# A change to a kernel

A Trainium2 kernel in raw Bass. Each change is traced through the code before it is run; then its result is given, and at the end why.

## The inputs

From the reference program:

~~~python
kernel_name = 'mk_xattn_ffn_d2_seqx_r8_d462a8'
~~~

The reference program's inputs, by name, type and shape:

~~~text
x: float32 [16, 128, 128]
ctx_1024: float32 [16, 128, 128]
L0_xattn_WQ: float32 [128, 128]
L0_xattn_WK: float32 [128, 128]
L0_xattn_WV: float32 [128, 128]
L0_xattn_WO: float32 [128, 128]
L0_xattn_bO: float32 [128]
L0_ffn_rw1: float32 [128, 128]
L0_ffn_rb1: float32 [128]
L0_ffn_rw2: float32 [128, 8]
L0_ffn_rb2: float32 [8]
L0_ffn_ew1: float32 [8, 128, 256]
L0_ffn_eb1: float32 [8, 256]
L0_ffn_ew2: float32 [8, 256, 128]
L0_ffn_eb2: float32 [8, 128]
L1_xattn_Wq: float32 [128, 128]
L1_xattn_bq: float32 [128]
L1_xattn_Wk: float32 [128, 128]
L1_xattn_bk: float32 [128]
L1_xattn_Wv: float32 [128, 128]
L1_xattn_bv: float32 [128]
L1_xattn_Wo: float32 [128, 128]
L1_xattn_bo: float32 [128]
L1_ffn_sim_matrix: float32 [128, 16]
L1_ffn_gates: float32 [16]
L1_ffn_q_proj: float32 [16, 128, 128]
L1_ffn_k_proj: float32 [16, 128, 128]
L1_ffn_v_proj: float32 [16, 128, 128]
L1_ffn_o_proj: float32 [16, 128, 128]
~~~

## The kernel

This version passes the check below. Parts that the changes do not touch are left out, as marked.

~~~python
import concourse.bass as bass
from concourse import mybir
from contextlib import ExitStack
import numpy as np
F32, F32R, BF16 = mybir.dt.float32, mybir.dt.float32r, mybir.dt.bfloat16
ALU = mybir.AluOpType
ACT = mybir.ActivationFunctionType
AX = mybir.AxisListType
B, S, D = 16, 128, 128
H, HD = 16, 8
KD = 4
QUADS, PER = 4, 4
SLOTS = 32
NEGMAX = 24
E0, H0 = 8, 256
HC = H0 // 128
E1 = 16
G, GT = 4, 4
GW = GT * S
EPS = 1e-5
TINY = 1e-24
SCALE = HD ** -0.5
SCALE1 = D ** -0.5
def r2(ap):
    return ap.bitcast(F32)
class Core:
    def __init__(self, nc, ctx):
        self.nc, self.ctx, self.phases = nc, ctx, 0
        self.bank = [ctx.enter_context(nc.psum_tensor(f"bank{i}", [128, 512], F32)) for i in range(8)]
        self.rooms, self.ew_place, self.proj_place = ExitStack(), ExitStack(), ExitStack()
        self.x = self.sb("x_res", [128, B, D])
    def sb(self, name, shape, dt=F32):
        return self.ctx.enter_context(self.nc.sbuf_tensor(name, shape, dt))
    def room(self):
        self.rooms.close()
        return lambda *what: self.at(self.rooms, *what)
    def at(self, stack, name, shape, dt=F32):
        return stack.enter_context(self.nc.sbuf_tensor(f"{name}_{self.phases}", shape, dt))
    def sem(self, name):
        one = self.nc.alloc_semaphore(name=name)
        self.sems.append(one)
        return one
# ... lines 43 to 49 left out
def chain(eng, sem):
    count = [0]
    def link(ins):
        count[0] += 1
        ins.then_inc(sem, 1)
        eng.wait_ge(sem, count[0])
    return link
PASSED = []
def stand(eng, sem, value):
    eng.wait_ge(sem, value)
    eng.sem_inc(PASSED[-1], 1)
def setup(nc, k, a):
    sb, sem = k.sb, k.sem
    k.ident = sb("ident", [128, 128])
    k.identr = sb("identr", [128, 128], F32R)
    k.identb = sb("identb", [128, 128], BF16)
    k.mask1 = sb("mask1", [128, S])
    k.mask_qk = sb("mask_qk", [128, PER, S], BF16)
    k.ones = sb("ones", [128, 128])
    k.iota = sb("iota", [128, E1])
    k.sel0 = sb("sel0", [128, E0, 128], F32R)
    k.sel1 = sb("sel1", [128, E1, 128], F32R)
    k.mhalf = sb("mhalf", [128, B])
    k.rope = sb("rope", [128, 2, HD])
    k.wq, k.wkv, k.wo, k.bo = [], [], [], []
    everywhere = lambda name: a[name].partition_broadcast(128)
    loads = [(k.x[:], a["x"]), (k.ident[:], a["c_ident"]), (k.mask1[:], a["c_mask"]),
             (k.iota[:], a["c_iota"]), (k.rope[:], a["c_rope"])]
# ... lines 78 to 94 left out
    k.eb2 = sb("eb2", [128, D])
# ... lines 96 to 105 left out
    proj_o = sb("proj_o", [128, E1, 128])
    k.p1 = [k.at(k.proj_place, f"proj{n}", [128, E1, 128]) for n in range(3)] + [proj_o]
    k.ew1 = k.at(k.ew_place, "ew1", [128, E0, H0])
    k.ew2 = k.at(k.ew_place, "ew2", [128, E0, HC, D])
    later = [[(k.rw1[:], a["rw1"]), (k.rb1[:], a["rb1"]), (k.rw2[:], a["rw2"]), (k.rb2[:], everywhere("rb2")),
              (k.ew1[:], a["ew1"]), (k.eb1[:], a["eb1"]), (k.ew2[:], a["ew2"]),
              (k.eb2[0:E0, :], a["eb2"]), (k.eb2[E0:2 * E0, :], a["eb2"]),
              (k.sim[:], a["sim"]), (k.gates[:], everywhere("gates")),
              (k.bq[:], everywhere("bq")), (k.bkv[:, 0:128], everywhere("bk")),
              (k.bkv[:, 128:256], everywhere("bv"))] + own[1],
             [(k.p1[n][:], a[f"proj{n}"]) for n in range(4)]]
    k.weights_in = [nc.alloc_semaphore(name=f"weights_in{n}") for n in range(2)]
    k.weight_loads = [len(group) for group in later]
# ... lines 119 to 124 left out
    with nc.Block() as block:
        @block.sync
        def _(sp):
            for dst, src in loads:
                sp.dma_start(dst, src).then_inc(s_load, 16)
            sp.wait_ge(s_load, 16 * len(loads))
        @block.gpsimd
        def _(pool):
            pool.memset(k.ones[:], 1.0).then_inc(s_pool, 1)
            pool.memset(k.mhalf[:], -0.5).then_inc(s_pool, 1)
            pool.wait_ge(s_pool, 2)
        @block.vector
        def _(dve):
            dve.wait_ge(s_load, 16 * len(loads))
            dve.tensor_copy(k.identr[:], k.ident[:]).then_inc(s_c, 1)
            dve.tensor_copy(k.identb[:], k.ident[:]).then_inc(s_c, 1)
            dve.tensor_copy(k.mask_qk[:], k.mask1[:].unsqueeze(1).broadcast_to([128, PER, S])).then_inc(s_c, 1)
            dve.wait_ge(s_c, 3)
ZEROED = 10
# ... lines 144 to 154 left out
    sb = k.room()
# ... lines 156 to 171 left out
def ffn_room(k, n):
# ... lines 173 to 177 left out
    else:
        k.ew1l = k.at(k.ew_place, "ew1_low", [128, E0, H0], F32R)
        k.ew2l = k.at(k.ew_place, "ew2_low", [128, E0, HC, D], F32R)
    sb = k.room()
    k.tn, k.tT = sb("t", [128, B, D]), sb("tT", [128, B, S])
    k.stat16, k.mv16, k.rstd16 = sb("stat16", [128, B, 6]), sb("mv16", [128, B, 2]), sb("rstd16", [128, B])
    k.wT, k.wpad = sb("wT", [128, B * S], F32R), sb("wpad", [128, B, 128], F32R)
    k.lg, k.ex, k.sel, k.tmp, k.best = (sb(s, [128, B, E1]) for s in ("logits", "ex", "chosen", "tmp", "best"))
    k.top, k.rn = sb("top", [128, 3, B]), sb("rn", [128, 2, B])
    k.hs, k.hw = ([sb(f"{s}{m}", [128, GW]) for m in range(2)] for s in ("hs", "hw"))
    k.zh, k.zl = ([sb(f"{s}{m}", [128, GW], F32R) for m in range(4)] for s in ("z_high", "z_low"))
    k.yT = sb("yT", [128, GW])
    if n:
        k.p1h = [sb(f"proj_high{m}", [128, E1, 128], F32R) for m in range(3)]
        k.oT, k.pT, k.vt, k.probs = (sb(s, [128, GW]) for s in ("oT", "probsT", "v_rows", "probs"))
        k.qkv = [sb(f"qkv{m}", [128, GW]) for m in range(3)]
# ... lines 194 to 197 left out
        k.silu = sb("router_silu", [128, G, GW])
def attention(nc, k, a, n):
# ... lines 200 to 202 left out
    IN, TK, TQ, SC, ST, PV = k.bank[0], k.bank[1], k.bank[2], k.bank[3:5], k.bank[5:7], k.bank[7]
    sem = lambda s: k.sem(f"L{n}_{s}")
    (xn_r, kv_r, kvc_r, xt_r, xtc_r, q_r, qc_r, kpad_r, ktr_r, kd_r, qpad_r, qtr_r, q1_r, vaug_r,
     s_r, max_r, slot_r, rez_r, q2tr_r, q2_r, st_r, exp_r, prob_r, pv_r, pvc_r, otr_r, on_r, ot_r, otc_r, op_r,
     res_r, var_r, rstd_r, kspin_r, khi_r, qspin_r, qhi_r, den_r, slot0_r, stat_r, bias_r, bo_r, qbias_r) = map(sem, (
        "xn", "kv", "kv_copied", "xT", "xT_copied", "q", "q_copied", "kpad", "k_turned", "kd",
        "qpad", "q_turned", "q1", "vaug", "scores", "max", "slots", "rezeroed", "q2_turned", "q2",
        "scoresT", "exp", "probs", "pv", "pv_copied", "pv_turned", "o", "oT", "oT_copied", "outproj",
        "residual", "var", "rstd", "k_spun", "k_high", "q_spun", "q_high", "den", "slot0", "stat",
        "k_bias", "x_bias", "q_bias"))
# ... lines 213 to 219 left out
    def early(b, by=2):
        return isinstance(b, int) and b < by
# ... lines 222 to 229 left out
    def isin(b):
        return not isinstance(b, int) or 0 <= b < B
    with nc.Block() as block:
        @block.sync
        def _(sp):
            def load_ctx(b, par):
                if not early(b):
                    stand(sp, kv_r, b - 1)
                sp.dma_start(k.ctxc[:, par, :], ctxT[:, bass.ds(b * S, S)]).then_inc(ctx_in[par], 16)
            def apart(dst, src, done):
                for j in range(PER):
                    rows = slice(SLOTS * j, SLOTS * (j + 1))
                    sp.dma_start(r2(dst[rows, :, j, :]), r2(src[rows, :, :])).then_inc(done, 16)
            def step(b, m):
                par, p, pp = m % 2, b + 1, 1 - m % 2
                if n == 0 and isinstance(b, int):
                    for dst, src, done in k.load_at.get(b, ()):
                        sp.dma_start(dst, src).then_inc(done, 16)
                if isin(b + 2):
                    load_ctx(b + 2, par)
                if isin(p):
                    stand(sp, kd_r, p + 1)
                    if not early(p):
                        sp.wait_ge(s_r, QUADS * (p - 1))
                    else:
                        sp.wait_ge(kexp_zero[pp], 1)
                    apart(k.kexp[pp], k.kd[(m + 1) % KD], kexp_r[pp])
                if isin(b):
                    stand(sp, q2_r, b + 1)
                    if not early(b):
                        sp.wait_ge(st_r, QUADS * (b - 1))
                    else:
                        sp.wait_ge(q2exp_zero[par], 1)
                    apart(k.q2exp[par], k.q2[par], q2exp_r[par])
            load_ctx(0, 0)
            steps(sp, step)
        @block.gpsimd
        def _(pool):
            def step(b, m):
                par, p, pp, s = m % 2, b + 1, 1 - m % 2, b - 1
                if isin(p + 1):
                    rstd(pool, k, p + 1, par, var_r, rstd_r)
                if isin(s):
                    stand(pool, q2tr_r, s + 1)
                    pool.memset(r2(k.qpad[pp][:, :, NEGMAX:NEGMAX + 2]), 0.0).then_inc(rez_r, 1)
                if isin(b):
                    if not early(b):
                        stand(pool, pv_r, QUADS * (b - 1))
                    heads = lambda t: t.rearrange("p (h d) -> p h d", d=HD)
                    v = heads(k.kvraw[:, par, D:2 * D])
                    if rope:
                        pool.tensor_tensor(k.vaug[par][:, :, 0:HD], v, heads(k.bkv[:, D:2 * D]), ALU.add).then_inc(vaug_r, 1)
                    else:
                        pool.tensor_copy(k.vaug[par][:, :, 0:HD], v).then_inc(vaug_r, 1)
                    pool.wait_ge(xn_r, b + 1)
                    pool.tensor_tensor(tile_of(k.x, b), tile_of(k.x, b), k.bo[n][:], ALU.add).then_inc(bo_r, 1)
                if isin(p):
                    stand(pool, qc_r, p + 1)
                    if isin(s):
                        stand(pool, rez_r, s + 1)
                    src = k.qraw[:, pp, :]
                    if rope:
                        pool.tensor_tensor(src, src, k.bq[:], ALU.add).then_inc(qbias_r, 1)
                        pool.wait_ge(qbias_r, p + 1)
                        src = spin(pool, k, src, 1, qspin_r, 4 * p)
                    split(pool, k.qpad[pp], src, (0, 1), 2, qhi_r, p, qpad_r)
                if isin(s) and n == 0:
                    for q in range(QUADS):
                        stand(pool, exp_r, QUADS * s + q + 1)
                        pool.affine_select(out=k.pt[q][:], in_=k.pt[q][:], compare_op=ALU.is_ge, fill=0.0, base=0,
                                           pattern=[[0, PER], [1, S]], channel_multiplier=-1).then_inc(prob_r, 1)
                if isinstance(b, int) and b == -1:
                    pool.memset(r2(k.q2exp[0][:]), 0.0).then_inc(q2exp_zero[0], 1)
            zero_pads(pool, k, pads_zero)
            rstd(pool, k, 0, 0, var_r, rstd_r)
            steps(pool, step)
# ... lines 306 to 509 left out
def turn(pe, bank, pad, identr, done):
    for q in range(QUADS):
        mm = pe.matmul(bank[:, q * S:q * S + S], pad[:, PER * q:PER * q + PER, :], identr[:], start=True, stop=True)
    mm.then_inc(done, 1)
# ... lines 514 to 535 left out
def tile_of(t, b):
    return t[:, b, :] if isinstance(b, int) else t[:, bass.ds(b, 1), :].rearrange("p a d -> p (a d)")
def rstd(pool, k, b, par, var_r, rstd_r):
    stand(pool, var_r, b + 1)
    pool.tensor_scalar(k.rstd[:, par, :], k.mv[:, par, 1:2], EPS, None, ALU.add).then_inc(rstd_r, 1)
    pool.wait_ge(rstd_r, 2 * b + 1)
    pool.tensor_tensor(k.rstd[:, par, :], k.rstd[:, par, :], k.mhalf[:, 0:1], ALU.pow).then_inc(rstd_r, 1)
# ... lines 543 to 546 left out
def normed(dve, k, b, par, out, rstd_r, xn_r, used, used_at):
# ... lines 548 to 550 left out
    dve.tensor_scalar(out, tile_of(k.x, b), k.mv[:, par, 0:1], k.rstd[:, par, :],
                      ALU.subtract, ALU.mult).then_inc(xn_r, 1)
def after(eng, sem, value):
    if not (isinstance(value, int) and value <= 0):
        eng.wait_ge(sem, value)
def halves(k, n):
    return list(zip(k.p1[0:3], k.p1h, k.p1l)) if n else [(k.ew1, k.ew1h, k.ew1l), (k.ew2, k.ew2h, k.ew2l)]
def route(nc, k, n):
    ffn_room(k, n)
    sem = lambda s: k.sem(f"R{n}_{s}")
    (stat_r, mv_r, rstd_r, pchain_r, chain_r, t_r, kept_r, tt_r, ttc_r, th_r, tl_r, hr_r, hrc_r, lg_r, rn_r, pad_r,
     for_exp, exped, wpad_r, turned, out_r, high_r, low_r, sel_r, sq_r, n2_r, n2c_r, sn_r, gate_r) = map(sem, (
        "stat", "mv", "rstd", "pool_chain", "dve_chain", "t", "x_plus_t", "tT", "tT_out", "tT_high", "tT_low",
        "router_up", "router_silu", "logits", "row_norm", "wpad_zero", "for_exp", "exped", "wpad", "w_turned", "wT",
        "w_high", "w_low", "selectors", "sim_squared", "sim_norm2", "sim_norm2_out", "sim_normed", "gate_exp"))
    E = E1 if n else E0
    TR, HR, LG = k.bank[0:4], (k.bank[4], k.bank[5], k.bank[7]), k.bank[6]
    group = lambda t, g: t[:, g * GT:(g + 1) * GT, :]
    flat = lambda t: t.rearrange("p t s -> p (t s)")
    wide = lambda x: x.unsqueeze(2).broadcast_to([128, B, E])
    lg = k.lg[:, :, 0:E]
    ex, sel, tmp, best = k.ex[:, :, 0:E], k.sel[:, :, 0:E], k.tmp[:, :, 0:E], k.best[:, :, 0:E]
    weights = halves(k, n)
    with nc.Block() as block:
        @block.gpsimd
        def _(pool):
            link = chain(pool, pchain_r)
            for g in range(G):
                r = k.rstd16[:, g * GT:(g + 1) * GT]
                pool.wait_ge(mv_r, GT * (g + 1))
                link(pool.tensor_scalar(r, k.mv16[:, g * GT:(g + 1) * GT, 1], EPS, None, ALU.add))
                pool.tensor_tensor(r, r, k.mhalf[:, 0:GT], ALU.pow).then_inc(rstd_r, 1)
            pool.wait_ge(rstd_r, G)
            var = k.mv16[:, :, 1]
            if n:
                r = k.rn[:, 0, :]
                link(pool.tensor_tensor(r, k.rstd16[:], k.rstd16[:], ALU.mult))
                link(pool.tensor_tensor(r, r, var, ALU.mult))
                link(pool.tensor_scalar(r, r, float(D), TINY, ALU.mult, ALU.max))
                pool.tensor_tensor(r, r, k.mhalf[:], ALU.pow).then_inc(rn_r, 1)
                pool.wait_ge(n2c_r, 1)
                link(pool.tensor_tensor(k.nrm[:, 1, :], k.nrm[:, 0, :], k.mhalf[:, 0:E1], ALU.pow))
                pool.tensor_tensor(k.sn[:], k.sim[:], k.nrm[:, 1, :], ALU.mult).then_inc(sn_r, 1)
            for i, (whole, high, low) in enumerate(weights):
                pool.wait_ge(high_r, i + 1)
                pool.tensor_tensor(low[:], whole[:], r2(high[:]), ALU.subtract).then_inc(low_r, 1)
            if n == 0:
                for g in range(G):
                    pool.wait_ge(th_r, g + 1)
                    pool.tensor_tensor(group(k.tl, g), group(k.tT, g), r2(group(k.th, g)), ALU.subtract).then_inc(tl_r, 1)
        @block.vector
        def _(dve):
            if n:
                dve.wait_ge(k.weights_in[0], 16 * k.weight_loads[0])
                dve.tensor_tensor(k.sq[:], k.sim[:], k.sim[:], ALU.mult).then_inc(sq_r, 1)
            def stats(g):
                for b in range(g * GT, (g + 1) * GT):
                    dve.bn_stats(k.stat16[:, b, :], k.x[:, b, :]).then_inc(stat_r, 1)
                for b in range(g * GT, (g + 1) * GT):
                    dve.wait_ge(stat_r, b + 1)
                    dve.bn_aggr(k.mv16[:, b, :], k.stat16[:, b, :]).then_inc(mv_r, 1)
            def norm(g):
                dve.wait_ge(mv_r, GT * (g + 1))
                dve.wait_ge(rstd_r, g + 1)
                for b in range(g * GT, (g + 1) * GT):
                    dve.tensor_scalar(k.tn[:, b, :], k.x[:, b, :], k.mv16[:, b, 0:1], k.rstd16[:, b:b + 1],
                                      ALU.subtract, ALU.mult).then_inc(t_r, 1)
            stats(0)
            for g in range(1, G):
                stats(g)
                norm(g - 1)
            norm(G - 1)
            dve.memset(r2(k.wpad[:]), 0.0).then_inc(pad_r, 1)
            rows = lambda first: k.ident[:, first:first + E].unsqueeze(2).broadcast_to([128, E, 128])
            SEL = k.sel1 if n else k.sel0
            dve.tensor_tensor(SEL[:], rows(0), rows(E), ALU.add).then_inc(sel_r, 1)
            if n == 0:
                dve.wait_ge(t_r, B)
                for g in range(G):
                    dve.tensor_tensor(group(k.x, g), group(k.x, g), group(k.tn, g), ALU.add).then_inc(kept_r, 1)
            link = chain(dve, chain_r)
            if n:
                dve.wait_ge(n2_r, 1)
                dve.tensor_scalar(k.nrm[:, 0, :], LG[:, 0:E1], TINY, None, ALU.max).then_inc(n2c_r, 1)
                dve.wait_ge(gate_r, 1)
                link(dve.tensor_scalar(k.sig[:], k.sig[:], 1.0, None, ALU.add))
                link(dve.reciprocal(k.sig[:], k.sig[:]))
# ... lines 638 to 660 left out
            if n:
# ... lines 662 to 667 left out
                top = k.rn[:, 1, :]
            dve.tensor_tensor(ex, lg, wide(top), ALU.subtract).then_inc(for_exp, 1)
            dve.wait_ge(exped, 1)
            link(dve.tensor_tensor(ex, ex, sel, ALU.mult))
            link(dve.tensor_reduce(k.rn[:, 1, :], ex, AX.X, ALU.add))
            link(dve.reciprocal(k.rn[:, 1, :], k.rn[:, 1, :]))
            link(dve.tensor_tensor(ex, ex, wide(k.rn[:, 1, :]), ALU.mult))
            dve.wait_ge(pad_r, 1)
            link(dve.tensor_copy(k.wpad[:, :, 0:E], ex))
            dve.tensor_tensor(k.wpad[:, :, E:2 * E], ex, r2(k.wpad[:, :, 0:E]), ALU.subtract).then_inc(wpad_r, 1)
            for g in range(1, G, 2):
                dve.wait_ge(turned, g + 1)
                dve.tensor_copy(k.wT[:, g * GW:(g + 1) * GW], TR[g][:]).then_inc(out_r, 1)
        @block.scalar
        def _(act):
            act.wait_ge(k.weights_in[n], 16 * k.weight_loads[n])
            for whole, high, _ in weights:
                act.activation(high[:], whole[:], ACT.Copy).then_inc(high_r, 1)
            if n:
                act.wait_ge(sq_r, 1)
                act.activation(k.sig[:], k.gates[:], ACT.Exp, scale=-1.0).then_inc(gate_r, 1)
            for g in range(G):
                act.wait_ge(tt_r, GT * (g + 1))
                act.activation(flat(group(k.tT, g)), TR[g][:], ACT.Copy).then_inc(ttc_r, 1)
            if n == 0:
                for g in range(G):
                    act.wait_ge(hr_r, g + 1)
                    act.activation(k.silu[:, g, :], HR[g % 3][:], ACT.Silu, bias=k.rb1[:]).then_inc(hrc_r, 1)
                for g in range(G):
                    act.activation(flat(group(k.th, g)), TR[g][:], ACT.Copy).then_inc(th_r, 1)
            act.wait_ge(for_exp, 1)
            act.activation(ex, ex, ACT.Exp).then_inc(exped, 1)
            for g in range(0, G, 2):
                act.wait_ge(turned, g + 1)
                act.activation(k.wT[:, g * GW:(g + 1) * GW], TR[g][:], ACT.Copy).then_inc(out_r, 1)
        @block.tensor
        def _(pe):
            def logits(g):
                for t in range(GT):
                    b = g * GT + t
                    rows = k.silu[:, g, t * S:(t + 1) * S] if n == 0 else k.tT[:, b, :]
                    pe.wait_ge(hrc_r if n == 0 else ttc_r, g + 1)
                    if n:
                        pe.wait_ge(sn_r, 1)
                    pe.matmul(LG[:, b * E:(b + 1) * E], rows, k.sn[:] if n else k.rw2[:], start=True, stop=True)\
                      .then_inc(lg_r, 1)
            if n:
                pe.wait_ge(sq_r, 1)
                pe.matmul(LG[:, 0:E1], k.ones[:], k.sq[:], start=True, stop=True).then_inc(n2_r, 1)
            for g in range(G):
                for t in range(GT):
                    b = g * GT + t
                    pe.wait_ge(t_r, b + 1)
                    pe.transpose(TR[g][:, t * S:t * S + S], k.tn[:, b, :], k.ident[:]).then_inc(tt_r, 1)
            for g in range(G + 1):
                if n == 0 and g < G:
                    pe.wait_ge(ttc_r, g + 1)
                    after(pe, hrc_r, g - 2)
                    pe.matmul(HR[g % 3][:], k.rw1[:], flat(group(k.tT, g)), start=True, stop=True).then_inc(hr_r, 1)
                if g > 1:
                    logits(g - 2)
            logits(G - 1)
            pe.wait_ge(wpad_r, 1)
            if n == 0:
                pe.wait_ge(th_r, G)
            for g in range(G):
                for t in range(GT):
                    mm = pe.matmul(TR[g][:, t * S:t * S + S], k.wpad[:, g * GT + t, :], k.identr[:],
                                   start=True, stop=True)
                mm.then_inc(turned, 1)
ATTEND_PE, ATTEND_DVE, ATTEND_ACT = (3, 9, 12), (6, 10, 14), (6, 8, 11)
OUT_PE, OUT_AT, ADD_AT = 1, 1, 2
LAST_PE, LAST_DVE = (2, 9, 13), (5, 9)
def three(pe, out, w, x, first, last):
    (wh, wl), (xh, xl) = w, x
    pe.matmul(out, wh, xh, start=first, stop=False)
    pe.matmul(out, wl, xh, start=False, stop=False)
    return pe.matmul(out, wh, xl, start=False, stop=last)
def experts0(nc, k):
    sem = lambda s: k.sem(f"X0_{s}")
    WB, U, Y, T = k.bank[0:2], k.bank[2:4], k.bank[4], k.bank[5]
    wb_r, u_r, silu_r, hw_r, high_r, low_r, down_r, y_r, yc_r, yt_r, res_r = map(sem, (
        "wB", "up", "silu", "weighted", "high", "low", "down", "y", "y_copied", "yT", "residual"))
    N = E0 * HC
    LAG, Z = 4, 4
    def groups(eng, body):
        body(0)
        with eng.Fori(1, G) as g:
            body(g)
        body(G)
    with nc.Block() as block:
        def low(eng, v):
            eng.tensor_tensor(k.zl[v % Z][:], k.hw[v % 2][:], r2(k.zh[v % Z][:]), ALU.subtract).then_inc(low_r, 1)
        @block.gpsimd
        def _(pool):
            with pool.Fori(0, G) as g:
                for v in range(N):
                    u = g * N + v
                    pool.wait_ge(high_r, u + 1)
                    low(pool, v)
        @block.vector
        def _(dve):
            def body(g):
                for v in range(N):
                    u = g * N + v
                    if v == LAG + 4 and not (isinstance(g, int) and g == 0):
                        dve.wait_ge(yt_r, g)
                        xg = k.x[:, bass.ds((g - 1) * GT, GT), :]
                        dve.tensor_tensor(xg, T[:].rearrange("p (t d) -> p t d", d=D), xg, ALU.add).then_inc(res_r, 1)
                    if isinstance(g, int) and g == G:
                        continue
                    e, c = v // HC, v % HC
                    if c == 0:
                        after(dve, wb_r, g * E0 + e + 1)
                    after(dve, silu_r, u + 1)
                    after(dve, low_r, u - 1)
                    dve.tensor_tensor(k.hw[c][:], k.hs[c][:], WB[e % 2][:], ALU.mult).then_inc(hw_r, 1)
            groups(dve, body)
        @block.scalar
        def _(act):
            def body(g):
                def high(u, v):
                    if isinstance(g, int) and u < 0:
                        return
                    act.wait_ge(hw_r, u + 1)
                    after(act, down_r, u + 1 - Z)
                    act.activation(k.zh[v % Z][:], k.hw[v % 2][:], ACT.Copy).then_inc(high_r, 1)
                for v in range(N):
                    u = g * N + v
                    if v == LAG and not (isinstance(g, int) and g == 0):
                        act.wait_ge(y_r, g)
                        act.activation(k.yT[:], Y[:], ACT.Copy).then_inc(yc_r, 1)
                    if not (isinstance(g, int) and g == G):
                        e, c = v // HC, v % HC
                        after(act, u_r, u + 1)
                        after(act, hw_r, u - 1)
                        act.activation(k.hs[c][:], U[c][:], ACT.Silu, bias=k.eb1[:, e, c:c + 1]).then_inc(silu_r, 1)
                    if not (isinstance(g, int) and g == G and v):
                        high(u - 1, (v - 1) % N)
            groups(act, body)
        @block.tensor
        def _(pe):
            def body(g):
                first, end = isinstance(g, int) and g == 0, isinstance(g, int) and g == G
                def down(v, u):
                    e, c = v // HC, v % HC
                    if v == 0:
                        if not first:
                            stand(pe, yc_r, g)
                        pe.matmul(Y[:], k.eb2[0:2 * E0, :], r2(k.wT[0:2 * E0, bass.ds(g * GW, GW)]), start=True, stop=False)
                    pe.wait_ge(low_r, u + 1)
                    three(pe, Y[:], (k.ew2h[:, e, c, :], k.ew2l[:, e, c, :]), (k.zh[v % Z][:], k.zl[v % Z][:]),
                          False, v == N - 1).then_inc(down_r, 1)
                for v in range(N):
                    u = g * N + v
                    e, c = v // HC, v % HC
                    if not end:
                        if c == 0:
                            after(pe, hw_r, u - 2)
                            pe.matmul(WB[e % 2][:], k.sel0[:, e, :], k.wT[:, bass.ds(g * GW, GW)], start=True,
                                      stop=True).then_inc(wb_r, 1)
                        after(pe, silu_r, u - 1)
                        at = slice(c * 128, (c + 1) * 128)
                        three(pe, U[c][:], (k.ew1h[:, e, at], k.ew1l[:, e, at]),
                              (k.th[:, bass.ds(g * GT, GT), :], k.tl[:, bass.ds(g * GT, GT), :]), True, True)\
                            .then_inc(u_r, 1)
                    if v < LAG and not first:
                        down(N - LAG + v, u - LAG)
                        if v == LAG - 1:
                            pe.wait_ge(down_r, g * N)
                            pe.sem_inc(y_r, 1)
                    if v >= LAG and not end:
                        down(v - LAG, u - LAG)
                    if v == LAG + 2 and not first:
                        pe.wait_ge(yc_r, g)
                        after(pe, res_r, g - 1)
                        for t in range(GT):
                            mm = pe.transpose(T[:, t * S:t * S + S], k.yT[:, t * S:t * S + S], k.ident[:])
                        mm.then_inc(yt_r, 1)
            groups(pe, body)
def experts1(nc, k, a):
    sem = lambda s: k.sem(f"X1_{s}")
    QKV, WB, A, M, O = k.bank[0:3], k.bank[3:5], k.bank[5], k.bank[6], k.bank[7]
    (wb_r, z_r, high_r, low_r, used_r, qkvc_r, qkv_r, owb_r, oz_r, oused_r, s_r, max_r, nms_r, exp_r, sum_r, p_r,
     pt_r, ptc_r, vn_r, vnc_r, o_r, oc_r, oT_r, oTc_r, out_r, put_r, sent_r) = map(sem, (
        "qkv_wB", "qkv_z", "qkv_high", "qkv_low", "qkv_used", "qkv_copied", "qkv", "o_wB", "o_z", "o_used", "scores",
        "max", "neg_max", "exp", "sum", "probs", "probsT", "probsT_copied", "v_turned", "v_copied", "o", "o_copied",
        "outT", "outT_copied", "out", "out_put", "sent"))
    N, Z = E1, 4
    with nc.Block() as block:
        @block.sync
        def _(sp):
            with sp.Fori(0, G) as g:
                stand(sp, put_r, g + 1)
                sp.dma_start(a["out"][:, bass.ds(g * GT, GT), :], k.x[:, bass.ds(g * GT, GT), :]).then_inc(sent_r, 16)
            sp.wait_ge(sent_r, 16 * G)
        @block.gpsimd
        def _(pool):
            with pool.Fori(0, G) as g:
                for e in range(N):
                    pool.wait_ge(high_r, g * N + e + 1)
                    pool.tensor_tensor(k.zl[e % Z][:], k.hw[e % 2][:], r2(k.zh[e % Z][:]), ALU.subtract).then_inc(low_r, 1)
        @block.vector
        def _(dve):
            def add(g):
                dve.wait_ge(out_r, g + 1)
                xg = k.x[:, bass.ds(g * GT, GT), :]
                dve.tensor_tensor(xg, A[:].rearrange("p (t d) -> p t d", d=D), xg, ALU.add).then_inc(put_r, 1)
            def attend(g, stage):
                if stage == 0:
                    dve.wait_ge(s_r, g + 1)
                    dve.tensor_reduce(k.nm4[:, 0:GT], A[:].rearrange("p (t s) -> p t s", s=S), AX.X, ALU.max,
                                      negate=True).then_inc(max_r, 1)
                    dve.wait_ge(max_r, g + 1)
                    dve.tensor_scalar(k.nm4[:, 0:GT], k.nm4[:, 0:GT], SCALE1, None, ALU.mult).then_inc(nms_r, 1)
                if stage == 1:
                    dve.wait_ge(exp_r, GT * (g + 1))
                    dve.reciprocal(k.nm4[:, 2 * GT:3 * GT], k.nm4[:, GT:2 * GT]).then_inc(sum_r, 1)
                    dve.wait_ge(sum_r, g + 1)
                    p3 = k.probs[:].rearrange("p (t s) -> p t s", s=S)
                    dve.tensor_tensor(p3, p3, k.nm4[:, 2 * GT:3 * GT].unsqueeze(2).broadcast_to([128, GT, S]), ALU.mult)\
                       .then_inc(p_r, 1)
                if stage == 2:
                    dve.wait_ge(o_r, g + 1)
                    dve.tensor_copy(k.oT[:], A[:]).then_inc(oc_r, 1)
            def body(g):
                for e in range(N):
                    if g != G:
                        v = g * N + e
                        dve.wait_ge(wb_r, v + 1)
                        after(dve, low_r, v - 1)
                        src = k.tT[:, bass.ds(g * GT, GT), :].rearrange("p t s -> p (t s)")
                        dve.tensor_tensor(k.hw[e % 2][:], src, WB[e % 2][:], ALU.mult).then_inc(z_r, 1)
                    if g != 0:
                        if g == G:
                            if e == 0:
                                dve.wait_ge(oz_r, (G - 1) * N)
                                attend(g - 1, 2)
                                add(g - 2)
                            continue
                        if e == ADD_AT and g != 1:
                            add(g - 2)
                        if e in ATTEND_DVE:
                            attend(g - 1, ATTEND_DVE.index(e))
                if g == 0:
                    return
                dve.wait_ge(oc_r, g)
                for e in range(N):
                    v = (g - 1) * N + e
                    dve.wait_ge(owb_r, v + 1)
                    after(dve, oused_r, v - 1)
                    dve.tensor_tensor(k.hs[e % 2][:], k.oT[:], WB[e % 2][:], ALU.mult).then_inc(oz_r, 1)
                    if g == G - 1 and e in LAST_DVE:
                        attend(g, LAST_DVE.index(e))
            for g in range(G + 1):
                body(g)
            add(G - 1)
        @block.scalar
        def _(act):
            def attend(g, stage):
                if stage == 0:
                    act.wait_ge(vn_r, g + 1)
                    act.activation(k.vt[:], M[:], ACT.Copy).then_inc(vnc_r, 1)
                if stage == 1:
                    act.wait_ge(nms_r, g + 1)
                    for t in range(GT):
                        act.activation(k.probs[:, t * S:t * S + S], A[:, t * S:t * S + S], ACT.Exp, scale=SCALE1,
                                       bias=k.nm4[:, t:t + 1], accum_out=k.nm4[:, GT + t:GT + t + 1]).then_inc(exp_r, 1)
                if stage == 2:
                    act.wait_ge(pt_r, g + 1)
                    act.activation(k.pT[:], M[:], ACT.Copy).then_inc(ptc_r, 1)
            def out(g):
                act.wait_ge(oT_r, g + 1)
                act.activation(k.yT[:], O[:], ACT.Copy).then_inc(oTc_r, 1)
            def body(g):
                for e in range(N):
                    if g != G:
                        v = g * N + e
                        act.wait_ge(z_r, v + 1)
                        after(act, used_r, v + 1 - Z)
                        act.activation(k.zh[e % Z][:], k.hw[e % 2][:], ACT.Copy).then_inc(high_r, 1)
                    if g != 0:
                        if g == G:
                            if e == 0:
                                out(g - 2)
                            continue
                        if e == OUT_AT and g != 1:
                            out(g - 2)
                        if e in ATTEND_ACT:
                            attend(g - 1, ATTEND_ACT.index(e))
                if g != G:
                    act.wait_ge(qkv_r, g + 1)
                    after(act, o_r, g)
                    for n in range(3):
                        act.activation(k.qkv[n][:], QKV[n][:], ACT.Copy).then_inc(qkvc_r, 1)
                if g == G - 1:
                    for stage in range(3):
                        attend(g, stage)
            for g in range(G + 1):
                body(g)
            out(G - 1)
        @block.tensor
        def _(pe):
            tile = lambda x, t: x[:, t * S:t * S + S]
            def weights(bank, e, g, done):
                pe.matmul(bank[:], k.sel1[:, e, :], k.wT[:, bass.ds(g * GW, GW)], start=True, stop=True).then_inc(done, 1)
            def qkv_weights(g, e):
                if e >= 2 or g < 2:
                    after(pe, z_r, g * N + e - 1)
                weights(WB[e % 2], e, g, wb_r)
            def attend(g, stage):
                if stage == 0:
                    pe.wait_ge(qkvc_r, 3 * (g + 1))
                    after(pe, put_r, min(g, G - 2))
                    for t in range(GT):
                        mm = pe.matmul(tile(A, t), tile(k.qkv[0], t), tile(k.qkv[1], t), start=True, stop=True)
                    mm.then_inc(s_r, 1)
                    for t in range(GT):
                        mm = pe.transpose(tile(M, t), tile(k.qkv[2], t), k.ident[:])
                    mm.then_inc(vn_r, 1)
                if stage == 1:
                    pe.wait_ge(p_r, g + 1)
                    pe.wait_ge(vnc_r, g + 1)
                    for t in range(GT):
                        mm = pe.transpose(tile(M, t), tile(k.probs, t), k.ident[:])
                    mm.then_inc(pt_r, 1)
                if stage == 2:
                    pe.wait_ge(ptc_r, g + 1)
                    for t in range(GT):
                        mm = pe.matmul(tile(A, t), tile(k.vt, t), tile(k.pT, t), start=True, stop=True)
                    mm.then_inc(o_r, 1)
            def out(g):
                pe.wait_ge(oTc_r, g + 1)
                after(pe, put_r, g)
                for t in range(GT):
                    mm = pe.transpose(tile(A, t), tile(k.yT, t), k.ident[:])
                mm.then_inc(out_r, 1)
            def body(g):
                def o_weights(e):
                    if e >= 2:
                        pe.wait_ge(oz_r, (g - 1) * N + e - 1)
                    elif g != G:
                        pe.wait_ge(z_r, g * N + N - 1 + e)
                    else:
                        pe.wait_ge(oz_r, (g - 1) * N - 1 + e)
                    weights(WB[e % 2], e, g - 1, owb_r)
                if g != G:
                    if g < 2:
                        qkv_weights(g, 0)
                        qkv_weights(g, 1)
                    after(pe, qkvc_r, 3 * g)
                for e in range(N):
                    if g != G:
                        v = g * N + e
                        if e + 2 < N:
                            qkv_weights(g, e + 2)
                        elif g != 0:
                            o_weights(e + 2 - N)
                        pe.wait_ge(high_r, v + 1)
                        pe.wait_ge(low_r, v + 1)
                        for bank, high, low in zip(QKV, k.p1h, k.p1l):
                            mm = three(pe, bank[:], (high[:, e, :], low[:, e, :]), (k.zh[e % Z][:], k.zl[e % Z][:]),
                                       e == 0, e == N - 1)
                        mm.then_inc(used_r, 1)
                    if g != 0:
                        if g == G:
                            if e == 0:
                                pe.wait_ge(oc_r, g)
                                o_weights(0)
                                o_weights(1)
                                out(g - 2)
                            continue
                        if e == OUT_PE and g != 1:
                            out(g - 2)
                        if e in ATTEND_PE:
                            attend(g - 1, ATTEND_PE.index(e))
                if g != G:
                    pe.wait_ge(used_r, g * N + N)
                    pe.sem_inc(qkv_r, 1)
                if g == 0:
                    return
                after(pe, oTc_r, g - 1)
                for e in range(N):
                    v = (g - 1) * N + e
                    if e + 2 < N:
                        o_weights(e + 2)
                    elif g + 1 < G:
                        pe.wait_ge(oz_r, v + 1)
                        qkv_weights(g + 1, e + 2 - N)
                    pe.wait_ge(oz_r, v + 1)
                    pe.matmul(O[:], k.p1[3][:, e, :], k.hs[e % 2][:], start=e == 0, stop=e == N - 1).then_inc(oused_r, 1)
                    if g == G - 1 and e in LAST_PE:
                        attend(g, LAST_PE.index(e))
                pe.wait_ge(oused_r, g * N)
                pe.sem_inc(oT_r, 1)
            for g in range(G + 1):
# ... lines 1064 to 1075 left out
        for place in (k.rooms, k.ew_place, k.proj_place):
            place.close()
def host(inputs):
# ... lines 1079 to 1096 left out
    o["c_iota"] = np.tile(E1 - np.arange(E1, dtype=np.float32), (128, 1))
# ... lines 1098 to 1103 left out
def kernel(**inputs):
# ... lines 1105 to 1108 left out
    a = {n: nc.dram_tensor(f"in_{n}", v.shape, mybir.dt.from_np(v.dtype), kind="ExternalInput").ap()
         for n, v in arrays.items()}
    a["out"] = nc.dram_tensor("out_y", (S, B, D), F32, kind="ExternalOutput").ap()
# ... lines 1112 to 1115 left out
~~~

## The check

Each version is built for the chip and then run in the instruction-level simulator with its race detector on. The run must end, and the outputs must be finite and agree with the reference within bounds. A version can fail by a data race, a semaphore race, a deadlock, NaN or inf, wrong values, a read of memory that it has not written, or a refusal by the build. The simulator fills memory that was never written with NaN and refuses most reads of bytes that still belong to an earlier tile.

## Change 1, to the kernel above

~~~diff
--- before.py
+++ after.py
@@ -16,6 +16,7 @@
 HC = H0 // 128
 E1 = 16
 G, GT = 4, 4
+RING = 8
 GW = GT * S
 EPS = 1e-5
 TINY = 1e-24
@@ -67,8 +68,7 @@
     k.mask_qk = sb("mask_qk", [128, PER, S], BF16)
     k.ones = sb("ones", [128, 128])
     k.iota = sb("iota", [128, E1])
-    k.sel0 = sb("sel0", [128, E0, 128], F32R)
-    k.sel1 = sb("sel1", [128, E1, 128], F32R)
+    k.wrows = [nc.dram_tensor(f"wrows{n}", (G, (E0, E1)[n], GW), F32).ap() for n in range(2)]
     k.mhalf = sb("mhalf", [128, B])
     k.rope = sb("rope", [128, 2, HD])
     k.wq, k.wkv, k.wo, k.bo = [], [], [], []
@@ -109,7 +109,7 @@
     k.ew2 = k.at(k.ew_place, "ew2", [128, E0, HC, D])
     later = [[(k.rw1[:], a["rw1"]), (k.rb1[:], a["rb1"]), (k.rw2[:], a["rw2"]), (k.rb2[:], everywhere("rb2")),
               (k.ew1[:], a["ew1"]), (k.eb1[:], a["eb1"]), (k.ew2[:], a["ew2"]),
-              (k.eb2[0:E0, :], a["eb2"]), (k.eb2[E0:2 * E0, :], a["eb2"]),
+              (k.eb2[0:E0, :], a["eb2"]),
               (k.sim[:], a["sim"]), (k.gates[:], everywhere("gates")),
               (k.bq[:], everywhere("bq")), (k.bkv[:, 0:128], everywhere("bk")),
               (k.bkv[:, 128:256], everywhere("bv"))] + own[1],
@@ -181,7 +181,8 @@
     sb = k.room()
     k.tn, k.tT = sb("t", [128, B, D]), sb("tT", [128, B, S])
     k.stat16, k.mv16, k.rstd16 = sb("stat16", [128, B, 6]), sb("mv16", [128, B, 2]), sb("rstd16", [128, B])
-    k.wT, k.wpad = sb("wT", [128, B * S], F32R), sb("wpad", [128, B, 128], F32R)
+    k.wT, k.wpad = sb("wT", [128, B * S]), sb("wpad", [128, B, 128])
+    k.wb = [sb(f"wb{m}", [128, GW]) for m in range(RING)]
     k.lg, k.ex, k.sel, k.tmp, k.best = (sb(s, [128, B, E1]) for s in ("logits", "ex", "chosen", "tmp", "best"))
     k.top, k.rn = sb("top", [128, 3, B]), sb("rn", [128, 2, B])
     k.hs, k.hw = ([sb(f"{s}{m}", [128, GW]) for m in range(2)] for s in ("hs", "hw"))
@@ -559,10 +560,10 @@
     ffn_room(k, n)
     sem = lambda s: k.sem(f"R{n}_{s}")
     (stat_r, mv_r, rstd_r, pchain_r, chain_r, t_r, kept_r, tt_r, ttc_r, th_r, tl_r, hr_r, hrc_r, lg_r, rn_r, pad_r,
-     for_exp, exped, wpad_r, turned, out_r, high_r, low_r, sel_r, sq_r, n2_r, n2c_r, sn_r, gate_r) = map(sem, (
+     for_exp, exped, wpad_r, turned, out_r, high_r, low_r, rows_r, sq_r, n2_r, n2c_r, sn_r, gate_r) = map(sem, (
         "stat", "mv", "rstd", "pool_chain", "dve_chain", "t", "x_plus_t", "tT", "tT_out", "tT_high", "tT_low",
         "router_up", "router_silu", "logits", "row_norm", "wpad_zero", "for_exp", "exped", "wpad", "w_turned", "wT",
-        "w_high", "w_low", "selectors", "sim_squared", "sim_norm2", "sim_norm2_out", "sim_normed", "gate_exp"))
+        "w_high", "w_low", "w_rows", "sim_squared", "sim_norm2", "sim_norm2_out", "sim_normed", "gate_exp"))
     E = E1 if n else E0
     TR, HR, LG = k.bank[0:4], (k.bank[4], k.bank[5], k.bank[7]), k.bank[6]
     group = lambda t, g: t[:, g * GT:(g + 1) * GT, :]
@@ -572,6 +573,12 @@
     ex, sel, tmp, best = k.ex[:, :, 0:E], k.sel[:, :, 0:E], k.tmp[:, :, 0:E], k.best[:, :, 0:E]
     weights = halves(k, n)
     with nc.Block() as block:
+        @block.sync
+        def _(sp):
+            sp.wait_ge(out_r, G)
+            for g in range(G):
+                sp.dma_start(k.wrows[n][g], k.wT[0:E, g * GW:(g + 1) * GW]).then_inc(rows_r, 16)
+            sp.wait_ge(rows_r, 16 * G)
         @block.gpsimd
         def _(pool):
             link = chain(pool, pchain_r)
@@ -620,10 +627,7 @@
                 stats(g)
                 norm(g - 1)
             norm(G - 1)
-            dve.memset(r2(k.wpad[:]), 0.0).then_inc(pad_r, 1)
-            rows = lambda first: k.ident[:, first:first + E].unsqueeze(2).broadcast_to([128, E, 128])
-            SEL = k.sel1 if n else k.sel0
-            dve.tensor_tensor(SEL[:], rows(0), rows(E), ALU.add).then_inc(sel_r, 1)
+            dve.memset(k.wpad[:], 0.0).then_inc(pad_r, 1)
             if n == 0:
                 dve.wait_ge(t_r, B)
                 for g in range(G):
@@ -671,10 +675,8 @@
             link(dve.tensor_tensor(ex, ex, sel, ALU.mult))
             link(dve.tensor_reduce(k.rn[:, 1, :], ex, AX.X, ALU.add))
             link(dve.reciprocal(k.rn[:, 1, :], k.rn[:, 1, :]))
-            link(dve.tensor_tensor(ex, ex, wide(k.rn[:, 1, :]), ALU.mult))
             dve.wait_ge(pad_r, 1)
-            link(dve.tensor_copy(k.wpad[:, :, 0:E], ex))
-            dve.tensor_tensor(k.wpad[:, :, E:2 * E], ex, r2(k.wpad[:, :, 0:E]), ALU.subtract).then_inc(wpad_r, 1)
+            dve.tensor_tensor(k.wpad[:, :, 0:E], ex, wide(k.rn[:, 1, :]), ALU.mult).then_inc(wpad_r, 1)
             for g in range(1, G, 2):
                 dve.wait_ge(turned, g + 1)
                 dve.tensor_copy(k.wT[:, g * GW:(g + 1) * GW], TR[g][:]).then_inc(out_r, 1)
@@ -732,8 +734,7 @@
                 pe.wait_ge(th_r, G)
             for g in range(G):
                 for t in range(GT):
-                    mm = pe.matmul(TR[g][:, t * S:t * S + S], k.wpad[:, g * GT + t, :], k.identr[:],
-                                   start=True, stop=True)
+                    mm = pe.transpose(TR[g][:, t * S:t * S + S], k.wpad[:, g * GT + t, :], k.ident[:])
                 mm.then_inc(turned, 1)
 ATTEND_PE, ATTEND_DVE, ATTEND_ACT = (3, 9, 12), (6, 10, 14), (6, 8, 11)
 OUT_PE, OUT_AT, ADD_AT = 1, 1, 2
@@ -745,9 +746,10 @@
     return pe.matmul(out, wh, xl, start=False, stop=last)
 def experts0(nc, k):
     sem = lambda s: k.sem(f"X0_{s}")
-    WB, U, Y, T = k.bank[0:2], k.bank[2:4], k.bank[4], k.bank[5]
-    wb_r, u_r, silu_r, hw_r, high_r, low_r, down_r, y_r, yc_r, yt_r, res_r = map(sem, (
-        "wB", "up", "silu", "weighted", "high", "low", "down", "y", "y_copied", "yT", "residual"))
+    U, Y, T = k.bank[2:4], k.bank[4], k.bank[5]
+    wb_r = [sem(f"wB{m}") for m in range(RING)]
+    u_r, silu_r, hw_r, high_r, low_r, down_r, y_r, yc_r, yt_r, res_r = map(sem, (
+        "up", "silu", "weighted", "high", "low", "down", "y", "y_copied", "yT", "residual"))
     N = E0 * HC
     LAG, Z = 4, 4
     def groups(eng, body):
@@ -758,6 +760,13 @@
     with nc.Block() as block:
         def low(eng, v):
             eng.tensor_tensor(k.zl[v % Z][:], k.hw[v % 2][:], r2(k.zh[v % Z][:]), ALU.subtract).then_inc(low_r, 1)
+        @block.sync
+        def _(sp):
+            for g in range(G):
+                for e in range(E0):
+                    if g:
+                        sp.wait_ge(hw_r, HC * ((g - 1) * E0 + e + 1))
+                    sp.dma_start(k.wb[e][:], k.wrows[0][g, e].partition_broadcast(128)).then_inc(wb_r[e], 16)
         @block.gpsimd
         def _(pool):
             with pool.Fori(0, G) as g:
@@ -778,10 +787,10 @@
                         continue
                     e, c = v // HC, v % HC
                     if c == 0:
-                        after(dve, wb_r, g * E0 + e + 1)
+                        dve.wait_ge(wb_r[e], g * 16 + 16)
                     after(dve, silu_r, u + 1)
                     after(dve, low_r, u - 1)
-                    dve.tensor_tensor(k.hw[c][:], k.hs[c][:], WB[e % 2][:], ALU.mult).then_inc(hw_r, 1)
+                    dve.tensor_tensor(k.hw[c][:], k.hs[c][:], k.wb[e][:], ALU.mult).then_inc(hw_r, 1)
             groups(dve, body)
         @block.scalar
         def _(act):
@@ -814,7 +823,7 @@
                     if v == 0:
                         if not first:
                             stand(pe, yc_r, g)
-                        pe.matmul(Y[:], k.eb2[0:2 * E0, :], r2(k.wT[0:2 * E0, bass.ds(g * GW, GW)]), start=True, stop=False)
+                        pe.matmul(Y[:], k.eb2[0:E0, :], k.wT[0:E0, bass.ds(g * GW, GW)], start=True, stop=False)
                     pe.wait_ge(low_r, u + 1)
                     three(pe, Y[:], (k.ew2h[:, e, c, :], k.ew2l[:, e, c, :]), (k.zh[v % Z][:], k.zl[v % Z][:]),
                           False, v == N - 1).then_inc(down_r, 1)
@@ -822,10 +831,6 @@
                     u = g * N + v
                     e, c = v // HC, v % HC
                     if not end:
-                        if c == 0:
-                            after(pe, hw_r, u - 2)
-                            pe.matmul(WB[e % 2][:], k.sel0[:, e, :], k.wT[:, bass.ds(g * GW, GW)], start=True,
-                                      stop=True).then_inc(wb_r, 1)
                         after(pe, silu_r, u - 1)
                         at = slice(c * 128, (c + 1) * 128)
                         three(pe, U[c][:], (k.ew1h[:, e, at], k.ew1l[:, e, at]),
@@ -847,19 +852,33 @@
             groups(pe, body)
 def experts1(nc, k, a):
     sem = lambda s: k.sem(f"X1_{s}")
-    QKV, WB, A, M, O = k.bank[0:3], k.bank[3:5], k.bank[5], k.bank[6], k.bank[7]
-    (wb_r, z_r, high_r, low_r, used_r, qkvc_r, qkv_r, owb_r, oz_r, oused_r, s_r, max_r, nms_r, exp_r, sum_r, p_r,
+    QKV, A, M, O = k.bank[0:3], k.bank[5], k.bank[6], k.bank[7]
+    wb_r = [sem(f"wB{m}") for m in range(RING)]
+    (z_r, high_r, low_r, used_r, qkvc_r, qkv_r, oz_r, oused_r, s_r, max_r, nms_r, exp_r, sum_r, p_r,
      pt_r, ptc_r, vn_r, vnc_r, o_r, oc_r, oT_r, oTc_r, out_r, put_r, sent_r) = map(sem, (
-        "qkv_wB", "qkv_z", "qkv_high", "qkv_low", "qkv_used", "qkv_copied", "qkv", "o_wB", "o_z", "o_used", "scores",
+        "qkv_z", "qkv_high", "qkv_low", "qkv_used", "qkv_copied", "qkv", "o_z", "o_used", "scores",
         "max", "neg_max", "exp", "sum", "probs", "probsT", "probsT_copied", "v_turned", "v_copied", "o", "o_copied",
         "outT", "outT_copied", "out", "out_put", "sent"))
     N, Z = E1, 4
+    ORDER = [(g - o, o, e) for g in range(G + 1) for o in range(2) if 0 <= g - o < G for e in range(N)]
+    place = {what: use for use, what in enumerate(ORDER)}
     with nc.Block() as block:
         @block.sync
         def _(sp):
-            with sp.Fori(0, G) as g:
-                stand(sp, put_r, g + 1)
-                sp.dma_start(a["out"][:, bass.ds(g * GT, GT), :], k.x[:, bass.ds(g * GT, GT), :]).then_inc(sent_r, 16)
+            def send(g):
+                sp.wait_ge(put_r, g + 1)
+                sp.dma_start(a["out"][:, g * GT:(g + 1) * GT, :], k.x[:, g * GT:(g + 1) * GT, :]).then_inc(sent_r, 16)
+            def broadcast(g, e, use):
+                sp.dma_start(k.wb[use % RING][:], k.wrows[1][g, e].partition_broadcast(128)).then_inc(wb_r[use % RING], 16)
+            for use, (g, o, e) in enumerate(ORDER):
+                if use >= RING:
+                    og, oo, oe = ORDER[use - RING]
+                    sp.wait_ge(oz_r if oo else z_r, og * N + oe + 1)
+                broadcast(g, e, use)
+                if o == 0 and e == N - 1 and g >= 2:
+                    send(g - 2)
+            send(G - 2)
+            send(G - 1)
             sp.wait_ge(sent_r, 16 * G)
         @block.gpsimd
         def _(pool):
@@ -894,10 +913,11 @@
                 for e in range(N):
                     if g != G:
                         v = g * N + e
-                        dve.wait_ge(wb_r, v + 1)
+                        use = place[g, 0, e]
+                        dve.wait_ge(wb_r[use % RING], 16 * (use // RING + 1))
                         after(dve, low_r, v - 1)
                         src = k.tT[:, bass.ds(g * GT, GT), :].rearrange("p t s -> p (t s)")
-                        dve.tensor_tensor(k.hw[e % 2][:], src, WB[e % 2][:], ALU.mult).then_inc(z_r, 1)
+                        dve.tensor_tensor(k.hw[e % 2][:], src, k.wb[use % RING][:], ALU.mult).then_inc(z_r, 1)
                     if g != 0:
                         if g == G:
                             if e == 0:
@@ -914,9 +934,10 @@
                 dve.wait_ge(oc_r, g)
                 for e in range(N):
                     v = (g - 1) * N + e
-                    dve.wait_ge(owb_r, v + 1)
+                    use = place[g - 1, 1, e]
+                    dve.wait_ge(wb_r[use % RING], 16 * (use // RING + 1))
                     after(dve, oused_r, v - 1)
-                    dve.tensor_tensor(k.hs[e % 2][:], k.oT[:], WB[e % 2][:], ALU.mult).then_inc(oz_r, 1)
+                    dve.tensor_tensor(k.hs[e % 2][:], k.oT[:], k.wb[use % RING][:], ALU.mult).then_inc(oz_r, 1)
                     if g == G - 1 and e in LAST_DVE:
                         attend(g, LAST_DVE.index(e))
             for g in range(G + 1):
@@ -969,12 +990,6 @@
         @block.tensor
         def _(pe):
             tile = lambda x, t: x[:, t * S:t * S + S]
-            def weights(bank, e, g, done):
-                pe.matmul(bank[:], k.sel1[:, e, :], k.wT[:, bass.ds(g * GW, GW)], start=True, stop=True).then_inc(done, 1)
-            def qkv_weights(g, e):
-                if e >= 2 or g < 2:
-                    after(pe, z_r, g * N + e - 1)
-                weights(WB[e % 2], e, g, wb_r)
             def attend(g, stage):
                 if stage == 0:
                     pe.wait_ge(qkvc_r, 3 * (g + 1))
@@ -1003,26 +1018,11 @@
                     mm = pe.transpose(tile(A, t), tile(k.yT, t), k.ident[:])
                 mm.then_inc(out_r, 1)
             def body(g):
-                def o_weights(e):
-                    if e >= 2:
-                        pe.wait_ge(oz_r, (g - 1) * N + e - 1)
-                    elif g != G:
-                        pe.wait_ge(z_r, g * N + N - 1 + e)
-                    else:
-                        pe.wait_ge(oz_r, (g - 1) * N - 1 + e)
-                    weights(WB[e % 2], e, g - 1, owb_r)
                 if g != G:
-                    if g < 2:
-                        qkv_weights(g, 0)
-                        qkv_weights(g, 1)
                     after(pe, qkvc_r, 3 * g)
                 for e in range(N):
                     if g != G:
                         v = g * N + e
-                        if e + 2 < N:
-                            qkv_weights(g, e + 2)
-                        elif g != 0:
-                            o_weights(e + 2 - N)
                         pe.wait_ge(high_r, v + 1)
                         pe.wait_ge(low_r, v + 1)
                         for bank, high, low in zip(QKV, k.p1h, k.p1l):
@@ -1032,9 +1032,6 @@
                     if g != 0:
                         if g == G:
                             if e == 0:
-                                pe.wait_ge(oc_r, g)
-                                o_weights(0)
-                                o_weights(1)
                                 out(g - 2)
                             continue
                         if e == OUT_PE and g != 1:
@@ -1049,11 +1046,6 @@
                 after(pe, oTc_r, g - 1)
                 for e in range(N):
                     v = (g - 1) * N + e
-                    if e + 2 < N:
-                        o_weights(e + 2)
-                    elif g + 1 < G:
-                        pe.wait_ge(oz_r, v + 1)
-                        qkv_weights(g + 1, e + 2 - N)
                     pe.wait_ge(oz_r, v + 1)
                     pe.matmul(O[:], k.p1[3][:, e, :], k.hs[e % 2][:], start=e == 0, stop=e == N - 1).then_inc(oused_r, 1)
                     if g == G - 1 and e in LAST_PE:
~~~

### Trace

1. Diff hunks, in order.
 - `RING = 8`: a constant for the new broadcast buffers.
 - setup: `sel0` and `sel1` go; `k.wrows`, two DRAM tensors of (4, 8, 512) and (4, 16, 512) F32, arrive.
 - setup loads: the second copy of `eb2`, rows 8 to 15, goes.
 - ffn_room: `wT` and `wpad` become F32; eight `wb` of [128, 512] F32 arrive.
 - route: `sel_r` becomes `rows_r`, a sync program stores `wT` to DRAM, the selector build goes, `wpad` is written in one DVE instruction, and the turn becomes a PE transpose into `TR`.
 - experts0: `WB` (banks 0, 1) and its matmuls go; sync broadcasts rows into `k.wb[e]` with eight semaphores; the bias matmul has K = 8.
 - experts1: `WB` (banks 3, 4) goes; `ORDER` and `place` give ring uses; sync broadcasts and sends the output; `qkv_weights` and `o_weights` and their waits go, as does `pe.wait_ge(oc_r, g)`.

2. Space. `sel0` frees 4096 bytes per partition and `sel1` frees 8192, 12288 together. `wb` takes 8 * 2048 = 16384, in ffn rooms only. Net growth there is 4096; attention rooms shrink by 12288. The visible part of the layer 0 room is large (about 123 KB if the left-out lines hold `th`, `tl` and the high halves), beside 32768 for the four `proj` tensors. Lines of `setup` and `ffn_room` are left out, so no true total can be formed. This remains a small uncertainty, not a finding.

3. Bias rows. `k.eb2[0:E0, :]` is loaded under that name and read as `k.eb2[0:E0, :]`. The other operand is `k.wT[0:E0, ...]`. Both are F32 on partitions 0 to 7. Formerly 16 rows held high and low parts; now 8 rows hold whole weights, so the sum is the same. The load count is `len(group)`, which follows the shorter list. Closed.

4. Route, `wpad`. `dve.memset(k.wpad[:], 0.0)` increments `pad_r`, and DVE waits for it before writing columns 0 to E-1. The inputs `ex` and `k.rn[:, 1, :]` come from linked instructions, each waited for. `wpad_r` reaches 1 once, and PE waits for 1 before transposing. Is any fixed `chain_r` count upset by two fewer links? `chain` counts its own links, so no. The transpose is F32 data with F32 `ident` into an F32 bank: legal.

5. Route, DRAM rows. ACT copies g = 0, 2 and DVE copies g = 1, 3 into `wT`, each incrementing `out_r`. Sync waits for all G = 4, so any order of the four meets one condition. Four stores raise `rows_r` to 64, which sync waits for before the block ends. The Trainium skill's DMA page says the full completion count means the data landed, so later broadcasts read written rows. Closed by `sp.wait_ge(rows_r, 16 * G)`.

6. experts0 ring. For g = 0, eight DMAs go to eight buffers. For g = 1, e = 0, sync waits `hw_r >= 2`, both uses of `wb[0]`. For g = 2, e = 3 it waits 2 * (8 + 3 + 1) = 24; the second use of e = 3 in group 1 is u = 16 + 7 = 23, whose completion makes 24. Last, g = 3, e = 7: 2 * 24 = 48. Correct. DVE waits `g * 16 + 16`. Could two DMAs share one semaphore in flight? The `hw_r` wait implies DVE already saw the previous 16, so no.

7. experts0, removed PE wait `after(pe, hw_r, u - 2)`. Did it guard anything besides `WB`? `U[c]` is guarded by `silu_r` u - 1, `Y` by `yc_r`, `T` by `res_r`, and `zh`/`zl` by ACT's `down_r` wait and by `low_r`. Nothing else relied on it.

8. experts1 ring order. `ORDER` is (0,0), (1,0), (0,1), (2,0), (1,1), (3,0), (2,1), (3,1), 16 uses each, 128 in all. DVE's `body(g)` runs the QKV loop for g, then the output loop for g - 1, the same order. Use 8 is (0,0,8): sync waits `z_r >= 1` for use 0. Use 32 is (0,1,0), and it waits on use 24, (1,0,8): `z_r >= 25`. Use 127 waits on use 119, (3,1,7): `oz_r >= 56`. DVE on use 127 waits 16 * 16 = 256 on semaphore 7. One DMA per semaphore is in flight, as in step 6. Closed.

9. Can `send` block the ring? After (2,0,15) sync waits `put_r >= 1`. Issuing that use needed `z_r >= 40`, (2,0,7), and DVE runs `add(0)` at e = 2 of that body, earlier. `send(1)` is alike in body(3). `send(2)` and `send(3)` follow all broadcasts. No cycle.

10. PE waits removed in experts1. Bank 5, `A`, has several users: stage 0 scores, the stage 2 product, and the `out` transposes. For g below G, take body(2). PE writes stage 2 of group 1 at e = 12, and DVE copies it at e = 14. Then DVE waits `oc_r` and only then produces `oz_r >= 17`. PE waits for that value in its output loop, before body(3) runs `out(1)`. So the copy of `A` is ordered before its next writer.

11. The last pass. In body(3), PE runs `attend(3, 2)` at e = 13 of the output loop, writing `A` and raising `o_r` to 4. DVE has only stages 0 and 1 in `LAST_DVE`. Stage 2 comes in DVE's body(4): `dve.wait_ge(oz_r, (G - 1) * N)`, that is 48, then `dve.wait_ge(o_r, 4)` and `dve.tensor_copy(k.oT[:], A[:]).then_inc(oc_r, 1)`.
 PE's body(4) at e = 0 formerly did `pe.wait_ge(oc_r, g)` with g = 4 and then two weight matmuls. Now it goes directly to `out(2)`, which transposes `k.yT` into `A`.

12. Does something else order that copy before `out(2)`? Its waits are `oTc_r >= 3` and `put_r >= 2`.
 - `put_r` 2 comes from `add(1)` in DVE's body(3), e = 2, before the copy.
 - `oTc_r` 3 comes from ACT's `out(2)`, which waits `oT_r` 3. PE raises that after `oused_r >= 48`, which needs `oz_r` 48. DVE's instruction giving `oz_r` 48 precedes the copy in program order.
 - ACT's preceding stages wait on `vn_r`, `nms_r` and `pt_r`; none is raised by the copy.
 The only increment on the copy is `oc_r` 4, now waited for by DVE alone. `oz_r` 49 follows the copy, but PE waits for it after `out(2)`. The read and the overwrite of `A` are unordered.

13. How would it appear? The ACT copy of `O` lies between `oz_r` 48 and the transposes, so timing may let the DVE copy finish first and keep values right. Order is still not established. The Trainium skill's PSUM page says PE writing a bank quadrant while VectorE reads it is a collision and must be guarded by a semaphore.

14. Other removed waits there: `O` keeps `oTc_r` g - 1, `QKV` keeps `qkvc_r` 3g, `hs` keeps `oused_r`, and `zh` keeps `used_r`. No second hole appears.

15. Weighing: the space question of step 2 is unproved. The missing edge on bank 5 exists on every schedule, since no chain of waits joins the copy and `out(2)`. The race detector should report it near the end of experts1, before any value comparison. The forecast is a data race.

Verdict before the run: it fails with a data race (chance of passing: 7 in 100).

### Result

The version failed with a data race.

~~~text
PsumBankConflict: PSUM bank conflict (core 0): PE WRITE(bank5) and the earlier DVE READ(bank5) both use PSUM bank 5, partitions 0-31, and nothing orders them: the earlier instruction is DVE instruction #892 and engine PE is only synchronized with DVE instructions through #891.
Prior Instruction I-8304 : DVE TensorCopy wait:S[X1_o]>=4 out=[dt.float32@oT_6_set:[[512, 128], [1, 512]]] in=[dt.float32@bank5_set:[[512, 128], [1, 512]]]  update:S[X1_o_copied]++1
Current Instruction I-9528 :  PE Matmult wait:S[X1_out_put]>=2 out=[dt.float32@bank5_set:[[512, 128], [1, 128]]] in=[dt.float32@ident_set:[[128, 128], [1, 128]], dt.float32@yT_6_set:[[512, 128], [1, 128]]] start_tensor_calc=True stop_tensor_calc=True is_transpose=True tile_size=(128, 128) tile_position=(0, 0) 
~~~

## Trying a fix

Steps 11 and 12 found this. DVE instruction #892 is the `oT` copy of bank 5 after `X1_o` 4; the PE transpose, waiting `X1_out_put` 2, knows DVE only through #891. A repair can make PE wait for `oc_r` 4 before `out(2)`, which the deleted `pe.wait_ge(oc_r, g)` supplied.

~~~diff
--- before.py
+++ after.py
@@ -1033,4 +1033,5 @@
                         if g == G:
                             if e == 0:
+                                pe.wait_ge(oc_r, g)
                                 out(g - 2)
                             continue
~~~

The copy itself raises `oc_r` to 4, so the wait orders it before every transpose of `out(2)`. No cycle arises: the copy needs `oz_r` 48 and `o_r` 4, both reachable from body(3), and `add(2)` follows it on DVE. Earlier passes keep their order through `oz_r`. No space or count changes. The remaining risk is a fault hidden until the end of the run, in the left-out lines or the values, and it is small. Chance of passing: 94 in 100.

The patched version passed the check.

The pass confirms that this one wait closes the reported conflict; it does not test the other hunks one by one, and the patched version was not run on a chip. The patch cures the fault and keeps the rest of the change. It gives up only an overlap of the DVE copy with `out(2)`, which was unsafe. The wait could also stand inside `out`, before its transposes, for the call `out(2)`.

## Why change 1 failed

The deciding rule is in the message and on the Trainium skill's PSUM page: accesses by two engines to one bank and quadrant need a semaphore. Before the change PE's deleted wait on the copy's own increment protected these lines. On a chip nothing guarantees the order without it. An overlap raises `PSUM_COLLISION` and can corrupt the read, and an early transpose overwrites data `k.oT` still needs.

The trace in hindsight. The forecast was right. Steps 11 and 12 decided it: they name the copy, the transposes and the two waits that stop short of it. The ring figures of steps 6 and 8 recount. Step 2 rested on left-out lines; the pass of the patched version settles that space suffices. That pass also supports steps 4 to 10 and 14 under the checker, since the patch adds only one wait. The trace named no second fault, and the run showed none.

To carry over. When instructions are removed together with a semaphore wait before them, trace every later access, in PSUM or elsewhere, that the wait also ordered, including the special last iteration. There the earlier access's increment may come after all the values that the later instruction still waits for.
